# A change to a kernel

A Trainium2 kernel in raw Bass for eight cores. Each change is traced through the code before it is run; then its result is given, and at the end why.

## The inputs

From the reference program:

~~~python
kernel_name = 'mk_rec_standalone_d1_rec_r8_43b0fc'
~~~

The reference program's inputs, by name, type and shape, before any split over the cores:

~~~text
r_dense: float32 [2048, 13]
r_sparse_idx: int32 [2048, 26]
L0_rec_bias: float32 [1, 1]
L0_rec_emb_tables: float32 [26, 12500, 64]
L0_rec_lin_tables: float32 [26, 12500]
L0_rec_Wd: float32 [13, 64]
L0_rec_Wld: float32 [13, 1]
L0_rec_bld: float32 [1]
L0_rec_W1: float32 [1728, 1024]
L0_rec_W2: float32 [1024, 512]
L0_rec_W3: float32 [512, 256]
L0_rec_Wout: float32 [256, 1]
~~~

## The kernel

This version passes the check below.

~~~python
from contextlib import ExitStack
import concourse.bass as bass
from concourse import mybir
F32 = mybir.dt.float32
F32R = mybir.dt.float32r
I32 = mybir.dt.int32
BF16 = mybir.dt.bfloat16
ALU = mybir.AluOpType
ACT = mybir.ActivationFunctionType
AX = mybir.AxisListType
P = 128
CORES = 8
BATCH, FEATURES, VOCAB, DIM, ND = 2048 // CORES, 26, 12500, 64, 13
H1, H2, H3 = 1024, 512, 256
TILES = BATCH // P
ROW = DIM + 1
AUG = ND + 2
FPC = P // DIM
CHUNKS = FEATURES // FPC
PAIR = FPC * ROW
EMB = slice(1, 1 + P)
STEPS = TILES * CHUNKS
BANK = 512
HALVES = H1 // BANK
K2, K3 = H1 // P, H2 // P
PIECE = 2 * P
Q1, Q2 = H1 // PIECE, H2 // PIECE
XRING = 4
STAGES = 4
EARLY = 3
BLOCKS = [(0, 4), (4, 8), (8, 12), (12, 13)]
NB = len(BLOCKS)
PARTS = NB + 1
S_HIDDEN1 = CHUNKS
S_LAYER2 = CHUNKS + 1
S_FM = CHUNKS + 2
S_RELU2 = S_LAYER2 + K2
S_LAYER3 = S_RELU2 + 1
FM_SUM, FM_Y = 2, 4
def deepfm(nc, table, idx, dense_t, dense_w, w1, w2, w3, w_out, out):
    with ExitStack() as ctx:
        def sb(name, shape, dt):
            return ctx.enter_context(nc.sbuf_tensor(name, shape, dt))
        def sem(name):
            return ctx.enter_context(nc.semaphore(name))
        w0_sb = sb("w0_sb", [DIM, H1], F32)
        w1_hi, w1_lo = sb("w1_hi", [P, CHUNKS, H1], F32R), sb("w1_lo", [P, CHUNKS, H1], F32R)
        stage = sb("stage", [P, STAGES, H1], F32)
        w2_sb = sb("w2_sb", [P, K2, H2], F32)
        w3_sb = sb("w3_sb", [P, K3, H3], F32)
        wo = sb("wo", [P, H3], F32)
        raw_idx = sb("raw_idx", [P, TILES, FEATURES], I32)
        feature = sb("feature", [P, TILES, FEATURES], I32)
        table_of = sb("table_of", [P, TILES, FEATURES], F32)
        held_idx = sb("held_idx", [P, TILES, FEATURES], F32)
        rows = sb("rows", [P, TILES, FEATURES], I32)
        emb = sb("emb", [P, TILES, CHUNKS, PAIR], F32)
        ident = sb("ident", [P, P], F32)
        dense = sb("dense", [AUG, BATCH], F32)
        dw = sb("dw", [AUG, P + 1], F32)
        xd = sb("xd", [DIM, BATCH], F32)
        x_hi, x_lo = sb("x_hi", [P, XRING, P], F32R), sb("x_lo", [P, XRING, P], F32R)
        hidden1 = sb("hidden1", [P, TILES, H1], F32)
        hidden2 = sb("hidden2", [P, TILES, H2], F32)
        products = sb("products", [P, H3], F32)
        h1_t = sb("h1_t", [P, TILES, K2, P], F32)
        h2_t = sb("h2_t", [P, TILES, K3, P], F32)
        junk = sb("junk", [P, BANK], BF16)
        part = sb("part", [P, PARTS + 1, PAIR], F32)
        sum_pair = sb("sum_pair", [P, PAIR], F32)
        sum_e = sb("sum_e", [P, DIM], F32)
        linear = sb("linear", [P, TILES], F32)
        sq_parts = sb("sq_parts", [P, TILES, PARTS], F32)
        sq = sb("sq", [P, TILES], F32)
        sum_sq = sb("sum_sq", [P, TILES], F32)
        shallow = sb("shallow", [P, TILES], F32)
        deep = sb("deep", [P, TILES], F32)
        y = sb("y", [P, TILES], F32)
        acc1 = ctx.enter_context(nc.psum_tensor("acc1", [P, TILES, HALVES, BANK], F32))
        late = ctx.enter_context(nc.psum_tensor("late", [P, 2, BANK], F32))
        acc2, acc3 = late[:, 0, :], late[:, 1, :]
        tp = ctx.enter_context(nc.psum_tensor("tp", [P, 2, BANK], F32))
        tpd = tp[:, 1, :]
        s_idx, s_dense, s_wo = sem("idx_landed"), sem("dense_landed"), sem("wo_landed")
        s_w0, s_w2, s_w3 = sem("w0_landed"), sem("w2_landed"), sem("w3_landed")
        s_w1 = [sem(f"w1_landed{c}") for c in range(CHUNKS)]
        s_feature, s_ident, s_zero = sem("feature_numbered"), sem("ident_ready"), sem("part_zeroed")
        s_calc, s_rows = sem("rows_chain"), sem("rows_ready")
        s_chunk = [sem(f"chunk_landed{s}") for s in range(STEPS)]
        s_demb, s_xd, s_dpart = sem("dense_embedded"), sem("xd_ready"), sem("dense_sums_copied")
        s_t, s_xhi, s_xlo, s_xused = sem("transposed"), sem("x_hi_ready"), sem("x_lo_ready"), sem("x_used")
        s_whp, s_whi, s_wlo = sem("w1_hi_in_psum"), sem("w1_hi_ready"), sem("w1_lo_ready")
        s_sq, s_sums, s_fm = sem("squares_done"), sem("block_sums"), sem("fm_chain")
        s_l1, s_r1a, s_r1v = sem("l1_done"), sem("relu1_act"), sem("relu1_dve")
        s_t1, s_h1a, s_h1v = sem("h1_transposed"), sem("h1_copied_act"), sem("h1_copied_dve")
        s_l2, s_r2a, s_r2v = sem("l2_done"), sem("relu2_act"), sem("relu2_dve")
        s_t2, s_h2a, s_h2v = sem("h2_transposed"), sem("h2_copied_act"), sem("h2_copied_dve")
        s_shallow = sem("shallow_chain")
        s_l3, s_deep, s_y, s_out = sem("l3_done"), sem("deep_ready"), sem("y_ready"), sem("out_landed")
        def piece1_t(t, q):
            if t == 0:
                return acc1[:, 0, q // 2, (q % 2) * PIECE:(q % 2 + 1) * PIECE]
            return tp[:, q, 0:PIECE] if q < 2 else acc1[:, 0, q - 2, 0:PIECE]
        def piece2_t(t, r):
            return acc1[:, 0, r, 0:PIECE] if t == 0 else tp[:, r, 0:PIECE]
        def acc2_half(t, r):
            if t == 0:
                return acc2[:, r * PIECE:(r + 1) * PIECE]
            return (acc2 if r == 0 else acc3)[:, 0:PIECE]
        def acc3_of(t):
            return acc3[:, 0:H3] if t == 0 else acc1[:, 1, 0, 0:H3]
        def rounded(c):
            banks = acc1[:, 1, :, :] if c % 2 == 0 else late[:, :, :]
            return banks.rearrange("p h n -> p (h n)")
        def square_count(t, b):
            return TILES + (NB + 1) * t + b + 1
        def step_done(s):
            t, c = divmod(s, CHUNKS)
            if c == CHUNKS - 1:
                return s_l1, HALVES * (t + 1)
            return s_xused, s - t + 1
        block = ctx.enter_context(nc.Block())
        @block.sync
        def _(sp):
            sp.dma_start(raw_idx[:, :, :], idx.rearrange("(p t) f -> p t f", t=TILES)).then_inc(s_idx, 16)
            sp.dma_start(w0_sb[:, :], w1[0:DIM, :]).then_inc(s_w0, 16)
            w1_chunks = w1[DIM:, :].rearrange("(c p) n -> c p n", p=P)
            for c in range(CHUNKS):
                if c >= STAGES:
                    sp.wait_ge(s_whi, c - STAGES + 1)
                    sp.wait_ge(s_wlo, c - STAGES + 1)
                sp.dma_start(stage[:, c % STAGES, :], w1_chunks[c]).then_inc(s_w1[c], 16)
            sp.dma_start(w2_sb[:, :, :], w2.rearrange("(k p) n -> p k n", p=P)).then_inc(s_w2, 16)
            sp.dma_start(w3_sb[:, :, :], w3.rearrange("(k p) n -> p k n", p=P)).then_inc(s_w3, 16)
            sp.dma_start(wo[:, :], w_out.to_broadcast([P, H3])).then_inc(s_wo, 16)
            sp.wait_ge(s_y, TILES)
            sp.dma_start(out.rearrange("(p t) o -> p (t o)", t=TILES), y[:, :]).then_inc(s_out, 16)
            sp.wait_ge(s_out, 16)
        @block.gpsimd
        def _(pool):
            pool.iota(feature[:, :, :], pattern=[[0, TILES], [1, FEATURES]], base=0,
                      channel_multiplier=0).then_inc(s_feature, 1)
            pool.memset(ident[:, :], 0.0).then_inc(s_ident, 1)
            pool.wait_ge(s_ident, 1)
            pool.affine_select(out=ident[:, :], in_=ident[:, :], compare_op=ALU.not_equal, fill=1.0, base=0,
                               pattern=[[-1, P]], channel_multiplier=1).then_inc(s_ident, 1)
            pool.wait_ge(s_rows, 1)
            for s in range(STEPS):
                t, c = divmod(s, CHUNKS)
                for f in range(FPC):
                    row = rows[:, t, FPC * c + f:FPC * c + f + 1]
                    pool.indirect_dma_start(
                        out=emb[:, t, c, f * ROW:(f + 1) * ROW], out_offset=None, in_=table[:, :],
                        in_offset=bass.IndirectOffsetOnAxis(ap=row, axis=0)).then_inc(s_chunk[s], 16)
        @block.scalar
        def _(act):
            act.dma_start(dw[:, :], dense_w).then_inc(s_dense, 16)
            act.dma_start(dense[:, :], dense_t).then_inc(s_dense, 16)
            def square(before, x, total):
                if before > 0:
                    act.wait_ge(s_sq, before)
                shape = junk[:, 0:x.free_size()]
                if len(x.shape) == 3:
                    shape = shape.rearrange("p (c d) -> p c d", d=x.shape[2])
                nc.scalar.activation(shape, x, ACT.Square, accum_out=total).then_inc(s_sq, 1)
            def dense_squares():
                act.wait_ge(s_dpart, 1)
                for t in range(TILES):
                    square(t, part[:, t * PARTS, ROW:ROW + DIM], sq_parts[:, t, NB:NB + 1])
            def x_step(s):
                act.wait_ge(s_t, s + 1)
                if s >= XRING:
                    act.wait_ge(*step_done(s - XRING))
                nc.scalar.activation(x_hi[:, s % XRING, :], tp[:, s % 2, 0:P], ACT.Copy).then_inc(s_xhi, 1)
            def split_weights(c):
                act.wait_ge(s_w1[c], 16)
                if c >= 2:
                    act.wait_ge(s_wlo, c - 1)
                nc.scalar.activation(rounded(c).bitcast(F32R), stage[:, c % STAGES, :], ACT.Copy).then_inc(s_whp, 1)
                nc.scalar.activation(w1_hi[:, c, :], stage[:, c % STAGES, :], ACT.Copy).then_inc(s_whi, 1)
            def block_squares(s):
                t, c = divmod(s, CHUNKS)
                for b, (c0, c1) in enumerate(BLOCKS):
                    if c == c1 - 1:
                        for cc in range(c0, c1):
                            act.wait_ge(s_chunk[t * CHUNKS + cc], 16 * FPC)
                        square(square_count(t, b) - 1, emb[:, t, c0:c1, EMB], sq_parts[:, t, b:b + 1])
            def relu1(t):
                act.wait_ge(s_l1, HALVES * t + 1)
                for q in range(Q1 // 2):
                    nc.scalar.activation(hidden1[:, t, q * PIECE:(q + 1) * PIECE],
                                         acc1[:, t, 0, q * PIECE:(q + 1) * PIECE], ACT.Relu).then_inc(s_r1a, 1)
            def copy1(t):
                for q in range(Q1 // 2):
                    act.wait_ge(s_t1, Q1 * t + (Q1 // 2 if t == 0 else q + 1))
                    nc.scalar.activation(h1_t[:, t, 2 * q:2 * q + 2, :],
                                         piece1_t(t, q).rearrange("p (k n) -> p k n", n=P),
                                         ACT.Copy).then_inc(s_h1a, 1)
            def relu2(t):
                act.wait_ge(s_l2, 1 if t == 0 else 2)
                nc.scalar.activation(hidden2[:, t, 0:PIECE], acc2_half(t, 0), ACT.Relu).then_inc(s_r2a, 1)
            def copy2(t):
                act.wait_ge(s_t2, Q2 * t + 1)
                nc.scalar.activation(h2_t[:, t, 0:2, :], piece2_t(t, 0).rearrange("p (k n) -> p k n", n=P),
                                     ACT.Copy).then_inc(s_h2a, 1)
            def sum_squares(t):
                act.wait_ge(s_fm, FM_SUM * t + 2)
                square(square_count(t, NB) - 1, sum_e[:, :], sum_sq[:, t:t + 1])
            act.wait_ge(s_demb, 1)
            nc.scalar.activation(xd[:, :], tpd[0:DIM, 0:BATCH], ACT.Copy).then_inc(s_xd, 1)
            split_weights(0)
            dense_squares()
            for c in range(1, EARLY):
                split_weights(c)
            for s in range(STEPS):
                x_step(s)
                if s + EARLY < CHUNKS:
                    split_weights(s + EARLY)
                if s == S_HIDDEN1:
                    relu1(0)
                    copy1(0)
                if s == S_RELU2:
                    relu2(0)
                    copy2(0)
                block_squares(s)
                if s == S_FM:
                    sum_squares(0)
            relu1(1)
            copy1(1)
            sum_squares(1)
            relu2(1)
            copy2(1)
        @block.vector
        def _(dve):
            def number_rows():
                nc.vector.scalar_tensor_tensor(table_of[:, :, :], raw_idx[:, :, :], 0.0, feature[:, :, :],
                                               ALU.is_lt, ALU.add).then_inc(s_calc, 1)
                nc.vector.tensor_scalar(held_idx[:, :, :], raw_idx[:, :, :], float(VOCAB - 1), float(-VOCAB), ALU.min,
                                        ALU.max).then_inc(s_calc, 1)
                dve.wait_ge(s_calc, 2)
                nc.vector.scalar_tensor_tensor(rows[:, :, :], table_of[:, :, :], float(VOCAB), held_idx[:, :, :],
                                               ALU.mult, ALU.add).then_inc(s_rows, 1)
            def rest(lo, whole, hi):
                return nc.vector.tensor_tensor(lo, whole, hi, ALU.subtract)
            def split_weights(c):
                dve.wait_ge(s_whp, c + 1)
                rest(w1_lo[:, c, :], stage[:, c % STAGES, :], rounded(c)).then_inc(s_wlo, 1)
            def x_step(s):
                dve.wait_ge(s_xhi, s + 1)
                rest(x_lo[:, s % XRING, :], tp[:, s % 2, 0:P],
                     x_hi[:, s % XRING, :].bitcast(F32)).then_inc(s_xlo, 1)
            def block_sums(s):
                t, c = divmod(s, CHUNKS)
                for b, (c0, c1) in enumerate(BLOCKS):
                    if c == c1 - 1:
                        for cc in range(c0, c1):
                            dve.wait_ge(s_chunk[t * CHUNKS + cc], 16 * FPC)
                        if t > 0:
                            dve.wait_ge(s_fm, FM_SUM * t)
                        nc.vector.tensor_reduce(part[:, 1 + b, :], emb[:, t, c0:c1, :].rearrange("p c d -> p d c"),
                                                AX.X, ALU.add).then_inc(s_sums, 1)
            def relu1(t):
                dve.wait_ge(s_l1, HALVES * t + 2)
                for q in range(Q1 // 2, Q1):
                    at = (q - Q1 // 2) * PIECE
                    nc.vector.tensor_scalar_max(hidden1[:, t, q * PIECE:(q + 1) * PIECE],
                                                acc1[:, t, 1, at:at + PIECE], 0.0).then_inc(s_r1v, 1)
            def copy1(t):
                for q in range(Q1 // 2, Q1):
                    dve.wait_ge(s_t1, Q1 * t + (Q1 if t == 0 else q + 1))
                    nc.vector.tensor_copy(h1_t[:, t, 2 * q:2 * q + 2, :],
                                          piece1_t(t, q).rearrange("p (k n) -> p k n", n=P)).then_inc(s_h1v, 1)
            def relu2(t):
                if t == 0:
                    dve.wait_ge(s_r2a, 1)
                else:
                    dve.wait_ge(s_l2, 3)
                nc.vector.tensor_scalar_max(hidden2[:, t, PIECE:2 * PIECE], acc2_half(t, 1), 0.0).then_inc(s_r2v, 1)
            def copy2(t):
                dve.wait_ge(s_t2, Q2 * t + 2)
                nc.vector.tensor_copy(h2_t[:, t, 2:4, :],
                                      piece2_t(t, 1).rearrange("p (k n) -> p k n", n=P)).then_inc(s_h2v, 1)
            def fm_sums(t):
                dve.wait_ge(s_sums, NB * (t + 1))
                dve.wait_ge(s_zero, 1)
                if t > 0:
                    dve.wait_ge(s_shallow, FM_Y * t)
                nc.vector.tensor_reduce(sum_pair[:, :], part[:, t:t + PARTS, :].rearrange("p n d -> p d n"),
                                        AX.X, ALU.add).then_inc(s_fm, 1)
                dve.wait_ge(s_fm, FM_SUM * t + 1)
                if t > 0:
                    dve.wait_ge(s_sq, square_count(0, NB))
                nc.vector.tensor_tensor(sum_e[:, :], sum_pair[:, 1:1 + DIM], sum_pair[:, ROW:ROW + DIM],
                                        ALU.add).then_inc(s_fm, 1)
            def fm_out(t):
                at = slice(t, t + 1)
                dve.wait_ge(s_sq, square_count(t, NB))
                nc.vector.tensor_reduce(sq[:, at], sq_parts[:, t, :], AX.X, ALU.add).then_inc(s_shallow, 1)
                nc.vector.tensor_tensor(linear[:, at], sum_pair[:, 0:1], sum_pair[:, PAIR - 1:PAIR],
                                        ALU.add).then_inc(s_shallow, 1)
                dve.wait_ge(s_shallow, FM_Y * t + 2)
                nc.vector.tensor_tensor(sq[:, at], sum_sq[:, at], sq[:, at], ALU.subtract).then_inc(s_shallow, 1)
                dve.wait_ge(s_shallow, FM_Y * t + 3)
                nc.vector.scalar_tensor_tensor(shallow[:, at], sq[:, at], 0.5, linear[:, at], ALU.mult,
                                               ALU.add).then_inc(s_shallow, 1)
            def layer4(t):
                dve.wait_ge(s_l3, t + 1)
                if t == 0:
                    dve.wait_ge(s_wo, 16)
                else:
                    dve.wait_ge(s_deep, t)
                nc.vector.scalar_tensor_tensor(products[:, :], acc3_of(t), 0.0, wo[:, :], ALU.max, ALU.mult,
                                               accum_out=deep[:, t:t + 1]).then_inc(s_deep, 1)
                dve.wait_ge(s_deep, t + 1)
                dve.wait_ge(s_shallow, FM_Y * (t + 1))
                nc.vector.tensor_tensor(y[:, t:t + 1], deep[:, t:t + 1], shallow[:, t:t + 1],
                                        ALU.add).then_inc(s_y, 1)
            nc.vector.memset(part[:, 0:PARTS + 1:PARTS, 0:ROW], 0.0).then_inc(s_zero, 1)
            dve.wait_ge(s_feature, 1)
            dve.wait_ge(s_idx, 16)
            number_rows()
            dve.wait_ge(s_xd, 1)
            nc.vector.tensor_copy(
                part[:, 0:PARTS + 1:PARTS, ROW:PAIR],
                tpd[:, BATCH:BATCH + TILES * ROW].rearrange("p (t d) -> p t d", d=ROW)).then_inc(s_dpart, 1)
            for c in range(EARLY):
                split_weights(c)
            for s in range(STEPS):
                x_step(s)
                if s + EARLY < CHUNKS:
                    split_weights(s + EARLY)
                if s == S_HIDDEN1:
                    relu1(0)
                    copy1(0)
                if s == S_RELU2:
                    relu2(0)
                    copy2(0)
                if s == S_LAYER3 + 1:
                    layer4(0)
                block_sums(s)
                if s == S_FM - 1:
                    fm_sums(0)
                if s == S_FM + 1:
                    fm_out(0)
            relu1(1)
            copy1(1)
            fm_sums(1)
            fm_out(1)
            relu2(1)
            copy2(1)
            layer4(1)
        @block.tensor
        def _(pe):
            def embed_dense():
                pe.wait_ge(s_dense, 32)
                nc.tensor.matmul(tpd[0:DIM, 0:BATCH], dw[:, 0:DIM], dense[:, :], start=True, stop=True)
                for t in range(TILES):
                    at = BATCH + t * ROW
                    last = nc.tensor.matmul(tpd[:, at:at + ROW], dense[:, t * P:(t + 1) * P], dw[:, DIM:P + 1],
                                            start=True, stop=True)
                last.then_inc(s_demb, 1)
            def dense_products(t):
                for half in range(HALVES):
                    nc.tensor.matmul(acc1[:, t, half, :], xd[:, t * P:(t + 1) * P],
                                     w0_sb[:, half * BANK:(half + 1) * BANK], start=True, stop=False,
                                     skip_group_check=True)
            def transpose_chunk(s):
                t, c = divmod(s, CHUNKS)
                pe.wait_ge(s_chunk[s], 16 * FPC)
                if s == 1:
                    pe.wait_ge(s_dpart, 1)
                if s >= 2:
                    pe.wait_ge(s_xlo, s - 1)
                nc.tensor.transpose(tp[:, s % 2, 0:P], emb[:, t, c, EMB], ident[:, :]).then_inc(s_t, 1)
            def chunk_product(s, x, w, half, stop=False):
                t, c = divmod(s, CHUNKS)
                return nc.tensor.matmul(acc1[:, t, half, :], x[:, s % XRING, :],
                                        w[:, c, half * BANK:(half + 1) * BANK],
                                        start=False, stop=stop, skip_group_check=True)
            def step(s):
                for half in range(HALVES):
                    chunk_product(s, x_hi, w1_hi, half)
                beside(s)
                transpose_chunk(s + 1)
                if s < CHUNKS:
                    pe.wait_ge(s_wlo, s + 1)
                for half in range(HALVES):
                    chunk_product(s, x_hi, w1_lo, half)
                pe.wait_ge(s_xlo, s + 1)
                for half in range(HALVES):
                    last = chunk_product(s, x_lo, w1_hi, half)
                last.then_inc(s_xused, 1)
            def last_step(s):
                if s < CHUNKS:
                    pe.wait_ge(s_wlo, s + 1)
                for half in range(HALVES):
                    for w in (w1_hi, w1_lo):
                        chunk_product(s, x_hi, w, half)
                    if half == 0:
                        if s + 1 < STEPS:
                            transpose_chunk(s + 1)
                        pe.wait_ge(s_xlo, s + 1)
                    chunk_product(s, x_lo, w1_hi, half, True).then_inc(s_l1, 1)
            def transpose1(t, q):
                if t == 0:
                    pe.wait_ge(s_r1a, Q1 // 2)
                    pe.wait_ge(s_r1v, Q1 // 2)
                elif q < Q1 // 2:
                    pe.wait_ge(s_r1a, Q1 // 2 * t + q + 1)
                else:
                    pe.wait_ge(s_r1v, Q1 // 2 * t + q - Q1 // 2 + 1)
                    pe.wait_ge(s_h2a, 1)
                    pe.wait_ge(s_h2v, 1)
                for k in range(2):
                    at = q * PIECE + k * P
                    last = nc.tensor.transpose(piece1_t(t, q)[:, k * P:(k + 1) * P], hidden1[:, t, at:at + P],
                                               ident[:, :])
                last.then_inc(s_t1, 1)
            def h1_ready(t, k):
                q = k // 2
                if q < Q1 // 2:
                    pe.wait_ge(s_h1a, Q1 // 2 * t + q + 1)
                else:
                    pe.wait_ge(s_h1v, Q1 // 2 * t + q - Q1 // 2 + 1)
            def layer2_first(k):
                h1_ready(0, k)
                if k == 0:
                    pe.wait_ge(s_w2, 16)
                last = nc.tensor.matmul(acc2[:, :], h1_t[:, 0, k, :], w2_sb[:, k, :], start=k == 0, stop=k == K2 - 1)
                if k == K2 - 1:
                    last.then_inc(s_l2, 1)
            def layer2_second(r):
                for k in range(K2):
                    h1_ready(1, k)
                    last = nc.tensor.matmul(acc2_half(1, r), h1_t[:, 1, k, :],
                                            w2_sb[:, k, r * PIECE:(r + 1) * PIECE], start=k == 0, stop=k == K2 - 1)
                last.then_inc(s_l2, 1)
            def transpose2(t, r):
                if r == 0:
                    pe.wait_ge(s_r2a, t + 1)
                else:
                    pe.wait_ge(s_r2v, t + 1)
                for k in range(2):
                    at = r * PIECE + k * P
                    last = nc.tensor.transpose(piece2_t(t, r)[:, k * P:(k + 1) * P], hidden2[:, t, at:at + P],
                                               ident[:, :])
                last.then_inc(s_t2, 1)
            def layer3(t, r):
                if r == 0:
                    pe.wait_ge(s_h2a, t + 1)
                else:
                    pe.wait_ge(s_h2v, t + 1)
                if t == 0 and r == 0:
                    pe.wait_ge(s_w3, 16)
                for k in (2 * r, 2 * r + 1):
                    last = nc.tensor.matmul(acc3_of(t), h2_t[:, t, k, :], w3_sb[:, k, :], start=k == 0,
                                            stop=k == K3 - 1)
                if r == Q2 - 1:
                    last.then_inc(s_l3, 1)
            def beside(s):
                if s == S_HIDDEN1:
                    for q in range(Q1):
                        transpose1(0, q)
                if S_LAYER2 <= s < S_LAYER2 + K2:
                    layer2_first(s - S_LAYER2)
                if s == S_RELU2:
                    for r in range(Q2):
                        transpose2(0, r)
                if s == S_LAYER3:
                    for r in range(Q2):
                        layer3(0, r)
            embed_dense()
            pe.wait_ge(s_w0, 16)
            pe.wait_ge(s_xd, 1)
            dense_products(0)
            pe.wait_ge(s_ident, 2)
            transpose_chunk(0)
            for s in range(STEPS):
                if s == CHUNKS:
                    dense_products(1)
                pe.wait_ge(s_xhi, s + 1)
                if s < CHUNKS:
                    pe.wait_ge(s_whi, s + 1)
                if s % CHUNKS == CHUNKS - 1:
                    last_step(s)
                else:
                    step(s)
            for q in range(Q1):
                transpose1(1, q)
            pe.wait_ge(s_deep, 1)
            layer2_second(0)
            layer2_second(1)
            transpose2(1, 0)
            transpose2(1, 1)
            layer3(1, 0)
            layer3(1, 1)
def kernel(**inputs):
    import numpy as np
    import concourse.bacc as bacc
    from concourse.bass_utils import run_bass_kernel_spmd as run
    a = {k: np.asarray(v) for k, v in inputs.items()}
    emb, lin = a["L0_rec_emb_tables"], a["L0_rec_lin_tables"]
    table = np.empty((FEATURES, VOCAB, ROW), np.float32)
    table[0::2, :, 0], table[0::2, :, 1:] = lin[0::2], emb[0::2]
    table[1::2, :, :DIM], table[1::2, :, DIM] = emb[1::2], lin[1::2]
    table = table.reshape(-1, ROW)
    ones = np.ones((CORES * BATCH, AUG - ND), np.float32)
    x = np.concatenate([a["r_dense"], ones], axis=1).reshape(CORES, P, TILES, AUG)
    dense_t = x.transpose(0, 3, 2, 1).reshape(CORES, AUG, BATCH)
    dense_w = np.zeros((AUG, 2 * DIM + 1), np.float32)
    dense_w[:ND, 0:DIM] = a["L0_rec_Wd"]
    dense_w[:ND, DIM:2 * DIM] = a["L0_rec_Wd"]
    dense_w[:ND, 2 * DIM:] = a["L0_rec_Wld"]
    dense_w[ND, 2 * DIM] = a["L0_rec_bld"][0]
    dense_w[ND + 1, 2 * DIM] = a["L0_rec_bias"][0, 0]
    idx = a["r_sparse_idx"].reshape(CORES, BATCH, FEATURES)
    shared = {"dense_w": dense_w, "w1": a["L0_rec_W1"], "w2": a["L0_rec_W2"], "w3": a["L0_rec_W3"],
              "w_out": a["L0_rec_Wout"].reshape(1, H3)}
    cores = [{k: np.ascontiguousarray(v) for k, v in
              {"table": table, "idx": idx[i], "dense_t": dense_t[i], **shared}.items()} for i in range(CORES)]
    nc = bacc.Bacc("TRN2", target_bir_lowering=False, num_devices=CORES)
    args = [nc.dram_tensor(k, v.shape, mybir.dt.from_np(v.dtype), kind="ExternalInput").ap()
            for k, v in cores[0].items()]
    out = nc.dram_tensor("y_out", (BATCH, 1), F32, kind="ExternalOutput").ap()
    deepfm(nc, *args, out)
    results = run(nc, cores, core_ids=list(range(CORES))).results
    return np.concatenate([r["y_out"] for r in results], axis=0)
~~~

## The check

Each version is built for the chip and then run in the instruction-level simulator with its race detector on. The run must end, and the outputs must be finite and agree with the reference within bounds. A version can fail by a data race, a semaphore race, a deadlock, NaN or inf, wrong values, a read of memory that it has not written, or a refusal by the build. The simulator fills memory that was never written with NaN and refuses most reads of bytes that still belong to an earlier tile.

## Change 1, to the kernel above

~~~diff
--- before.py
+++ after.py
@@ -28,14 +28,18 @@
 XRING = 4
 STAGES = 4
 EARLY = 3
+SLOTS = 14
+UNITS_W2, UNIT_W3, UNITS = CHUNKS, CHUNKS + 4, CHUNKS + 5
 BLOCKS = [(0, 4), (4, 8), (8, 12), (12, 13)]
 NB = len(BLOCKS)
 PARTS = NB + 1
 S_HIDDEN1 = CHUNKS
-S_LAYER2 = CHUNKS + 1
+S_LAYER2 = CHUNKS + 2
 S_FM = CHUNKS + 2
 S_RELU2 = S_LAYER2 + K2
 S_LAYER3 = S_RELU2 + 1
+SPLIT_WITH = {n - EARLY: n for n in range(EARLY, SLOTS)}
+SPLIT_WITH.update({CHUNKS + 1 + n - SLOTS: n for n in range(SLOTS, UNITS)})
 FM_SUM, FM_Y = 2, 4
 def deepfm(nc, table, idx, dense_t, dense_w, w1, w2, w3, w_out, out):
     with ExitStack() as ctx:
@@ -44,10 +48,8 @@
         def sem(name):
             return ctx.enter_context(nc.semaphore(name))
         w0_sb = sb("w0_sb", [DIM, H1], F32)
-        w1_hi, w1_lo = sb("w1_hi", [P, CHUNKS, H1], F32R), sb("w1_lo", [P, CHUNKS, H1], F32R)
+        w_hi, w_lo = sb("w_hi", [P, SLOTS, H1], F32R), sb("w_lo", [P, SLOTS, H1], F32R)
         stage = sb("stage", [P, STAGES, H1], F32)
-        w2_sb = sb("w2_sb", [P, K2, H2], F32)
-        w3_sb = sb("w3_sb", [P, K3, H3], F32)
         wo = sb("wo", [P, H3], F32)
         raw_idx = sb("raw_idx", [P, TILES, FEATURES], I32)
         feature = sb("feature", [P, TILES, FEATURES], I32)
@@ -63,8 +65,8 @@
         hidden1 = sb("hidden1", [P, TILES, H1], F32)
         hidden2 = sb("hidden2", [P, TILES, H2], F32)
         products = sb("products", [P, H3], F32)
-        h1_t = sb("h1_t", [P, TILES, K2, P], F32)
-        h2_t = sb("h2_t", [P, TILES, K3, P], F32)
+        h1_hi, h1_lo = sb("h1_hi", [P, K2, P], F32R), sb("h1_lo", [P, K2, P], F32R)
+        h2_hi, h2_lo = sb("h2_hi", [P, K3, P], F32R), sb("h2_lo", [P, K3, P], F32R)
         junk = sb("junk", [P, BANK], BF16)
         part = sb("part", [P, PARTS + 1, PAIR], F32)
         sum_pair = sb("sum_pair", [P, PAIR], F32)
@@ -82,19 +84,19 @@
         tp = ctx.enter_context(nc.psum_tensor("tp", [P, 2, BANK], F32))
         tpd = tp[:, 1, :]
         s_idx, s_dense, s_wo = sem("idx_landed"), sem("dense_landed"), sem("wo_landed")
-        s_w0, s_w2, s_w3 = sem("w0_landed"), sem("w2_landed"), sem("w3_landed")
-        s_w1 = [sem(f"w1_landed{c}") for c in range(CHUNKS)]
+        s_w0 = sem("w0_landed")
+        s_w = [sem(f"w_landed{n}") for n in range(UNITS)]
         s_feature, s_ident, s_zero = sem("feature_numbered"), sem("ident_ready"), sem("part_zeroed")
         s_calc, s_rows = sem("rows_chain"), sem("rows_ready")
         s_chunk = [sem(f"chunk_landed{s}") for s in range(STEPS)]
         s_demb, s_xd, s_dpart = sem("dense_embedded"), sem("xd_ready"), sem("dense_sums_copied")
         s_t, s_xhi, s_xlo, s_xused = sem("transposed"), sem("x_hi_ready"), sem("x_lo_ready"), sem("x_used")
-        s_whp, s_whi, s_wlo = sem("w1_hi_in_psum"), sem("w1_hi_ready"), sem("w1_lo_ready")
+        s_whp, s_whi, s_wlo = sem("w_hi_in_psum"), sem("w_hi_ready"), sem("w_lo_ready")
         s_sq, s_sums, s_fm = sem("squares_done"), sem("block_sums"), sem("fm_chain")
         s_l1, s_r1a, s_r1v = sem("l1_done"), sem("relu1_act"), sem("relu1_dve")
-        s_t1, s_h1a, s_h1v = sem("h1_transposed"), sem("h1_copied_act"), sem("h1_copied_dve")
+        s_t1, s_h1hi, s_h1lo = sem("h1_transposed"), sem("h1_hi_ready"), sem("h1_lo_ready")
         s_l2, s_r2a, s_r2v = sem("l2_done"), sem("relu2_act"), sem("relu2_dve")
-        s_t2, s_h2a, s_h2v = sem("h2_transposed"), sem("h2_copied_act"), sem("h2_copied_dve")
+        s_t2, s_h2hi, s_h2lo = sem("h2_transposed"), sem("h2_hi_ready"), sem("h2_lo_ready")
         s_shallow = sem("shallow_chain")
         s_l3, s_deep, s_y, s_out = sem("l3_done"), sem("deep_ready"), sem("y_ready"), sem("out_landed")
         def piece1_t(t, q):
@@ -109,9 +111,20 @@
             return (acc2 if r == 0 else acc3)[:, 0:PIECE]
         def acc3_of(t):
             return acc3[:, 0:H3] if t == 0 else acc1[:, 1, 0, 0:H3]
-        def rounded(c):
-            banks = acc1[:, 1, :, :] if c % 2 == 0 else late[:, :, :]
-            return banks.rearrange("p h n -> p (h n)")
+        def landed(n):
+            return stage[:, n % STAGES, :]
+        def rounded(n):
+            if n >= SLOTS:
+                return [(slice(h * BANK, (h + 1) * BANK), acc3[:, :]) for h in range(HALVES)]
+            banks = acc1[:, 1, :, :] if n % 2 == 0 else late[:, :, :]
+            return [(slice(0, H1), banks.rearrange("p h n -> p (h n)"))]
+        def parts_before(n):
+            return n if n <= SLOTS else SLOTS + HALVES * (n - SLOTS)
+        def w2_at(w, k, a, b):
+            at = k % 2 * H2
+            return w[:, (UNITS_W2 + k // 2) % SLOTS, at + a:at + b]
+        def w3_at(w, k):
+            return w[:, UNIT_W3 % SLOTS, k * H3:(k + 1) * H3]
         def square_count(t, b):
             return TILES + (NB + 1) * t + b + 1
         def step_done(s):
@@ -125,14 +138,21 @@
             sp.dma_start(raw_idx[:, :, :], idx.rearrange("(p t) f -> p t f", t=TILES)).then_inc(s_idx, 16)
             sp.dma_start(w0_sb[:, :], w1[0:DIM, :]).then_inc(s_w0, 16)
             w1_chunks = w1[DIM:, :].rearrange("(c p) n -> c p n", p=P)
-            for c in range(CHUNKS):
-                if c >= STAGES:
-                    sp.wait_ge(s_whi, c - STAGES + 1)
-                    sp.wait_ge(s_wlo, c - STAGES + 1)
-                sp.dma_start(stage[:, c % STAGES, :], w1_chunks[c]).then_inc(s_w1[c], 16)
-            sp.dma_start(w2_sb[:, :, :], w2.rearrange("(k p) n -> p k n", p=P)).then_inc(s_w2, 16)
-            sp.dma_start(w3_sb[:, :, :], w3.rearrange("(k p) n -> p k n", p=P)).then_inc(s_w3, 16)
-            sp.dma_start(wo[:, :], w_out.to_broadcast([P, H3])).then_inc(s_wo, 16)
+            w2_units = w2.rearrange("(u k p) n -> u p k n", p=P, k=2)
+            for n in range(UNITS):
+                if n >= STAGES:
+                    sp.wait_ge(s_whp, parts_before(n - STAGES + 1))
+                    sp.wait_ge(s_wlo, parts_before(n - STAGES + 1))
+                if n < CHUNKS:
+                    sp.dma_start(landed(n), w1_chunks[n]).then_inc(s_w[n], 16)
+                elif n < UNIT_W3:
+                    sp.dma_start(landed(n).rearrange("p (k n) -> p k n", n=H2),
+                                 w2_units[n - UNITS_W2]).then_inc(s_w[n], 16)
+                else:
+                    sp.dma_start(landed(n).rearrange("p (k n) -> p k n", n=H3),
+                                 w3.rearrange("(k p) n -> p k n", p=P)).then_inc(s_w[n], 16)
+                if n == UNITS_W2:
+                    sp.dma_start(wo[:, :], w_out.to_broadcast([P, H3])).then_inc(s_wo, 16)
             sp.wait_ge(s_y, TILES)
             sp.dma_start(out.rearrange("(p t) o -> p (t o)", t=TILES), y[:, :]).then_inc(s_out, 16)
             sp.wait_ge(s_out, 16)
@@ -172,12 +192,19 @@
                 if s >= XRING:
                     act.wait_ge(*step_done(s - XRING))
                 nc.scalar.activation(x_hi[:, s % XRING, :], tp[:, s % 2, 0:P], ACT.Copy).then_inc(s_xhi, 1)
-            def split_weights(c):
-                act.wait_ge(s_w1[c], 16)
-                if c >= 2:
-                    act.wait_ge(s_wlo, c - 1)
-                nc.scalar.activation(rounded(c).bitcast(F32R), stage[:, c % STAGES, :], ACT.Copy).then_inc(s_whp, 1)
-                nc.scalar.activation(w1_hi[:, c, :], stage[:, c % STAGES, :], ACT.Copy).then_inc(s_whi, 1)
+            def split_weights(n):
+                act.wait_ge(s_w[n], 16)
+                if n >= SLOTS:
+                    act.wait_ge(*step_done(CHUNKS + n - SLOTS))
+                for i, (at, bank) in enumerate(rounded(n)):
+                    if n == SLOTS and i == 0:
+                        act.wait_ge(s_wlo, SLOTS)
+                    elif n >= SLOTS:
+                        act.wait_ge(s_wlo, parts_before(n) + i)
+                    elif n >= 2:
+                        act.wait_ge(s_wlo, n - 1)
+                    nc.scalar.activation(w_hi[:, n % SLOTS, at], landed(n)[:, at], ACT.Copy).then_inc(s_whi, 1)
+                    nc.scalar.activation(bank.bitcast(F32R), landed(n)[:, at], ACT.Copy).then_inc(s_whp, 1)
             def block_squares(s):
                 t, c = divmod(s, CHUNKS)
                 for b, (c0, c1) in enumerate(BLOCKS):
@@ -191,18 +218,24 @@
                     nc.scalar.activation(hidden1[:, t, q * PIECE:(q + 1) * PIECE],
                                          acc1[:, t, 0, q * PIECE:(q + 1) * PIECE], ACT.Relu).then_inc(s_r1a, 1)
             def copy1(t):
-                for q in range(Q1 // 2):
-                    act.wait_ge(s_t1, Q1 * t + (Q1 // 2 if t == 0 else q + 1))
-                    nc.scalar.activation(h1_t[:, t, 2 * q:2 * q + 2, :],
+                if t > 0:
+                    act.wait_ge(s_l2, t)
+                for q in range(Q1):
+                    act.wait_ge(s_t1, Q1 * t + q + 1)
+                    nc.scalar.activation(h1_hi[:, 2 * q:2 * q + 2, :],
                                          piece1_t(t, q).rearrange("p (k n) -> p k n", n=P),
-                                         ACT.Copy).then_inc(s_h1a, 1)
+                                         ACT.Copy).then_inc(s_h1hi, 1)
             def relu2(t):
                 act.wait_ge(s_l2, 1 if t == 0 else 2)
                 nc.scalar.activation(hidden2[:, t, 0:PIECE], acc2_half(t, 0), ACT.Relu).then_inc(s_r2a, 1)
             def copy2(t):
-                act.wait_ge(s_t2, Q2 * t + 1)
-                nc.scalar.activation(h2_t[:, t, 0:2, :], piece2_t(t, 0).rearrange("p (k n) -> p k n", n=P),
-                                     ACT.Copy).then_inc(s_h2a, 1)
+                if t > 0:
+                    act.wait_ge(s_l3, t)
+                for r in range(Q2):
+                    act.wait_ge(s_t2, Q2 * t + r + 1)
+                    nc.scalar.activation(h2_hi[:, 2 * r:2 * r + 2, :],
+                                         piece2_t(t, r).rearrange("p (k n) -> p k n", n=P),
+                                         ACT.Copy).then_inc(s_h2hi, 1)
             def sum_squares(t):
                 act.wait_ge(s_fm, FM_SUM * t + 2)
                 square(square_count(t, NB) - 1, sum_e[:, :], sum_sq[:, t:t + 1])
@@ -214,8 +247,8 @@
                 split_weights(c)
             for s in range(STEPS):
                 x_step(s)
-                if s + EARLY < CHUNKS:
-                    split_weights(s + EARLY)
+                if s in SPLIT_WITH:
+                    split_weights(SPLIT_WITH[s])
                 if s == S_HIDDEN1:
                     relu1(0)
                     copy1(0)
@@ -242,9 +275,10 @@
                                                ALU.mult, ALU.add).then_inc(s_rows, 1)
             def rest(lo, whole, hi):
                 return nc.vector.tensor_tensor(lo, whole, hi, ALU.subtract)
-            def split_weights(c):
-                dve.wait_ge(s_whp, c + 1)
-                rest(w1_lo[:, c, :], stage[:, c % STAGES, :], rounded(c)).then_inc(s_wlo, 1)
+            def split_weights(n):
+                for i, (at, bank) in enumerate(rounded(n)):
+                    dve.wait_ge(s_whp, parts_before(n) + i + 1)
+                    rest(w_lo[:, n % SLOTS, at], landed(n)[:, at], bank).then_inc(s_wlo, 1)
             def x_step(s):
                 dve.wait_ge(s_xhi, s + 1)
                 rest(x_lo[:, s % XRING, :], tp[:, s % 2, 0:P],
@@ -266,10 +300,11 @@
                     nc.vector.tensor_scalar_max(hidden1[:, t, q * PIECE:(q + 1) * PIECE],
                                                 acc1[:, t, 1, at:at + PIECE], 0.0).then_inc(s_r1v, 1)
             def copy1(t):
-                for q in range(Q1 // 2, Q1):
-                    dve.wait_ge(s_t1, Q1 * t + (Q1 if t == 0 else q + 1))
-                    nc.vector.tensor_copy(h1_t[:, t, 2 * q:2 * q + 2, :],
-                                          piece1_t(t, q).rearrange("p (k n) -> p k n", n=P)).then_inc(s_h1v, 1)
+                for q in range(Q1):
+                    dve.wait_ge(s_h1hi, Q1 * t + q + 1)
+                    pair = slice(2 * q, 2 * q + 2)
+                    rest(h1_lo[:, pair, :], piece1_t(t, q).rearrange("p (k n) -> p k n", n=P),
+                         h1_hi[:, pair, :].bitcast(F32)).then_inc(s_h1lo, 1)
             def relu2(t):
                 if t == 0:
                     dve.wait_ge(s_r2a, 1)
@@ -277,9 +312,11 @@
                     dve.wait_ge(s_l2, 3)
                 nc.vector.tensor_scalar_max(hidden2[:, t, PIECE:2 * PIECE], acc2_half(t, 1), 0.0).then_inc(s_r2v, 1)
             def copy2(t):
-                dve.wait_ge(s_t2, Q2 * t + 2)
-                nc.vector.tensor_copy(h2_t[:, t, 2:4, :],
-                                      piece2_t(t, 1).rearrange("p (k n) -> p k n", n=P)).then_inc(s_h2v, 1)
+                for r in range(Q2):
+                    dve.wait_ge(s_h2hi, Q2 * t + r + 1)
+                    pair = slice(2 * r, 2 * r + 2)
+                    rest(h2_lo[:, pair, :], piece2_t(t, r).rearrange("p (k n) -> p k n", n=P),
+                         h2_hi[:, pair, :].bitcast(F32)).then_inc(s_h2lo, 1)
             def fm_sums(t):
                 dve.wait_ge(s_sums, NB * (t + 1))
                 dve.wait_ge(s_zero, 1)
@@ -327,8 +364,8 @@
                 split_weights(c)
             for s in range(STEPS):
                 x_step(s)
-                if s + EARLY < CHUNKS:
-                    split_weights(s + EARLY)
+                if s in SPLIT_WITH:
+                    split_weights(SPLIT_WITH[s])
                 if s == S_HIDDEN1:
                     relu1(0)
                     copy1(0)
@@ -379,28 +416,28 @@
                                         start=False, stop=stop, skip_group_check=True)
             def step(s):
                 for half in range(HALVES):
-                    chunk_product(s, x_hi, w1_hi, half)
+                    chunk_product(s, x_hi, w_hi, half)
                 beside(s)
                 transpose_chunk(s + 1)
                 if s < CHUNKS:
                     pe.wait_ge(s_wlo, s + 1)
                 for half in range(HALVES):
-                    chunk_product(s, x_hi, w1_lo, half)
+                    chunk_product(s, x_hi, w_lo, half)
                 pe.wait_ge(s_xlo, s + 1)
                 for half in range(HALVES):
-                    last = chunk_product(s, x_lo, w1_hi, half)
+                    last = chunk_product(s, x_lo, w_hi, half)
                 last.then_inc(s_xused, 1)
             def last_step(s):
                 if s < CHUNKS:
                     pe.wait_ge(s_wlo, s + 1)
                 for half in range(HALVES):
-                    for w in (w1_hi, w1_lo):
+                    for w in (w_hi, w_lo):
                         chunk_product(s, x_hi, w, half)
                     if half == 0:
                         if s + 1 < STEPS:
                             transpose_chunk(s + 1)
                         pe.wait_ge(s_xlo, s + 1)
-                    chunk_product(s, x_lo, w1_hi, half, True).then_inc(s_l1, 1)
+                    chunk_product(s, x_lo, w_hi, half, True).then_inc(s_l1, 1)
             def transpose1(t, q):
                 if t == 0:
                     pe.wait_ge(s_r1a, Q1 // 2)
@@ -409,32 +446,29 @@
                     pe.wait_ge(s_r1a, Q1 // 2 * t + q + 1)
                 else:
                     pe.wait_ge(s_r1v, Q1 // 2 * t + q - Q1 // 2 + 1)
-                    pe.wait_ge(s_h2a, 1)
-                    pe.wait_ge(s_h2v, 1)
+                    pe.wait_ge(s_h2lo, Q2)
                 for k in range(2):
                     at = q * PIECE + k * P
                     last = nc.tensor.transpose(piece1_t(t, q)[:, k * P:(k + 1) * P], hidden1[:, t, at:at + P],
                                                ident[:, :])
                 last.then_inc(s_t1, 1)
-            def h1_ready(t, k):
-                q = k // 2
-                if q < Q1 // 2:
-                    pe.wait_ge(s_h1a, Q1 // 2 * t + q + 1)
-                else:
-                    pe.wait_ge(s_h1v, Q1 // 2 * t + q - Q1 // 2 + 1)
-            def layer2_first(k):
-                h1_ready(0, k)
-                if k == 0:
-                    pe.wait_ge(s_w2, 16)
-                last = nc.tensor.matmul(acc2[:, :], h1_t[:, 0, k, :], w2_sb[:, k, :], start=k == 0, stop=k == K2 - 1)
+            def three_products(acc, hi, lo, w, k, first, last):
+                nc.tensor.matmul(acc, hi[:, k, :], w(w_hi, k), start=first, stop=False)
+                nc.tensor.matmul(acc, hi[:, k, :], w(w_lo, k), start=False, stop=False)
+                return nc.tensor.matmul(acc, lo[:, k, :], w(w_hi, k), start=False, stop=last)
+            def layer2(t, acc, cols, k):
+                if t == 0:
+                    pe.wait_ge(s_whi, parts_before(UNITS_W2 + k // 2 + 1))
+                    pe.wait_ge(s_wlo, parts_before(UNITS_W2 + k // 2 + 1))
+                pe.wait_ge(s_h1lo, Q1 * t + k // 2 + 1)
+                last = three_products(acc, h1_hi, h1_lo, lambda w, k: w2_at(w, k, *cols), k, k == 0, k == K2 - 1)
                 if k == K2 - 1:
                     last.then_inc(s_l2, 1)
+            def layer2_first(k):
+                layer2(0, acc2[:, :], (0, H2), k)
             def layer2_second(r):
                 for k in range(K2):
-                    h1_ready(1, k)
-                    last = nc.tensor.matmul(acc2_half(1, r), h1_t[:, 1, k, :],
-                                            w2_sb[:, k, r * PIECE:(r + 1) * PIECE], start=k == 0, stop=k == K2 - 1)
-                last.then_inc(s_l2, 1)
+                    layer2(1, acc2_half(1, r), (r * PIECE, (r + 1) * PIECE), k)
             def transpose2(t, r):
                 if r == 0:
                     pe.wait_ge(s_r2a, t + 1)
@@ -446,15 +480,12 @@
                                                ident[:, :])
                 last.then_inc(s_t2, 1)
             def layer3(t, r):
-                if r == 0:
-                    pe.wait_ge(s_h2a, t + 1)
-                else:
-                    pe.wait_ge(s_h2v, t + 1)
                 if t == 0 and r == 0:
-                    pe.wait_ge(s_w3, 16)
+                    pe.wait_ge(s_whi, parts_before(UNITS))
+                    pe.wait_ge(s_wlo, parts_before(UNITS))
+                pe.wait_ge(s_h2lo, Q2 * t + r + 1)
                 for k in (2 * r, 2 * r + 1):
-                    last = nc.tensor.matmul(acc3_of(t), h2_t[:, t, k, :], w3_sb[:, k, :], start=k == 0,
-                                            stop=k == K3 - 1)
+                    last = three_products(acc3_of(t), h2_hi, h2_lo, w3_at, k, k == 0, k == K3 - 1)
                 if r == Q2 - 1:
                     last.then_inc(s_l3, 1)
             def beside(s):
~~~

### Trace

1. Hunks in order.
 - Constants: `SLOTS = 14`, units 13..17 for w2 and w3, `S_LAYER2` 14→15, `SPLIT_WITH`.
 - SBUF: `w_hi`/`w_lo` [P,14,1024] replace `w1_hi`/`w1_lo`; `w2_sb` and `w3_sb` go; `h1_hi`/`h1_lo`, `h2_hi`/`h2_lo` (F32R, no tile axis) replace `h1_t`, `h2_t`.
 - Semaphores: `s_w` (18), `s_h1hi`, `s_h1lo`, `s_h2hi`, `s_h2lo`.
 - Helpers: `rounded` uses bank `acc3` in halves from unit 14; `parts_before`, `w2_at`, `w3_at`.
 - SP: one loop of 18 loads through `stage`.
 - ACT and DVE: `split_weights`, `copy1`, `copy2` now give hi on ACT and rest on DVE.
 - PE: three products per k in layers 2 and 3, with new waits.

2. Space. The slots grow by 2 × 4096 B per partition, `w2_sb` gives back 16384 and `w3_sb` 4096. The hi/lo pairs equal the old `h1_t` and `h2_t` sizes. The total falls by 12288 B, so it fits.

3. Schedule. `SPLIT_WITH` maps s=0..10 to n=3..13 and s=14..17 to n=14..17. Layer 2 runs at s=15..22, `S_RELU2`=23, `S_LAYER3`=24, and `layer4(0)` on DVE at s=25. Step 24 is an ordinary `step`, so `beside(24)` runs. All indices lie below 26.

4. Slot reuse: does unit 14 overwrite slot 0 while PE still needs chunk 0? ACT waits `step_done(13)`, which is (s_xused, 13). The increments come from steps 0..11 and then 13, so 13 means step 13, tile 1 chunk 0, is finished. Units 15, 16 and 17 wait for steps 14, 15 and 16 and reuse slots 1, 2 and 3. DVE writes `w_lo` only after `s_whp`, issued on ACT behind that wait. Closed.

5. Staging: for n=4 SP waits `s_whp` 1 and `s_wlo` 1; for n=17 `parts_before(14)`=14 on both. The `w_hi` copy reads the stage before the `s_whp` copy on ACT; does a whp count cover it? The Trainium skill's PSUM page states that ScalarE's queue is strict FIFO, and the increment sits on the later ACT instruction. The order rests on that statement.

6. PSUM banks of the split. Unit 12 uses `acc1[:,1]`, and `last_step(12)` waits `s_wlo` 13 before `dense_products(1)`. Unit 13 uses `late`; ACT waits `s_wlo` 12, which frees unit 11. Unit 14 part 0 waits 14 and part 1 waits 15; unit 15 waits 16 and 17; unit 17 waits 20 and 21. `layer2_first(0)` at s=15 writes `acc2` after `s_wlo` 14. The bank `acc3` is next written by layer 3 after `s_wlo` 22. These banks are ordered.

7. Weights of layer 2: k=0,1 read slot 13, k=2,3 slot 0, k=4,5 slot 1, k=6,7 slot 2. The waits are 14, 16, 18, 20 on both semaphores, equal to whole units finished. Layer 3 reads slot 3 after 22. Each column range lies inside 1024. Every matmul pairs F32R with F32R, and each `rest` has at most one PSUM input. Legal.

8. Deadlock: ACT at s=14 waits for step 13 of PE. Step 13 needs `s_xhi` 14, issued earlier by ACT, the four transposes after `relu1(0)`, and `s_xlo` 14 from DVE before its `copy1`. ACT `copy1(0)` waits `s_t1`, DVE waits `s_h1hi`, and PE waits for neither until layer 2 at step 15. No cycle.

9. `copy1(0)`. The old ACT line waited `Q1 // 2 if t == 0`, that is `s_t1` ≥ 2, and the old DVE line waited 4. The new ACT line is `act.wait_ge(s_t1, Q1 * t + q + 1)`. At t=0 the values are 1, 2, 3, 4. `piece1_t(0, q)` is `acc1[:, 0, q // 2, (q % 2) * PIECE:...]`, so q=0 and q=1 share bank 0 at columns 0..255 and 256..511, while q=2 and q=3 share bank 1.

10. Does anything hold PE back between q=0 and q=1? `transpose1(0, q)` waits only `s_r1a` 2 and `s_r1v` 2, both already met after q=0. PE therefore issues the q=1 transposes into bank 0 directly after the increment to 1. On that same value ACT starts reading bank 0 columns 0..255. All 128 partitions, so all quadrants, are common to both. The bytes are disjoint, but the PSUM page of the Trainium skill says that two engines in one bank and quadrant collide at different addresses too. Nothing orders these two.

11. Does DVE collide as well? DVE waits `s_h1hi` 1 and then reads `piece1_t(0, 0)` in bank 0. ACT meanwhile goes on to q=1 with `s_t1` 2, also bank 0. ACT never waits on `s_h1lo`, so this is a second unordered pair; the skill page counts reads against reads. Bank 1 repeats both for q=2 and q=3.

12. Tile 1 in the same function: q=0,1 are `tp` banks 0 and 1, q=2,3 are `acc1[:,0,0]` and `acc1[:,0,1]`, four separate banks. ACT and DVE run one piece apart, in different banks. The fault belongs to tile 0.

13. `copy2`: pieces for tile 0 are banks `acc1[:,0,0]` and `acc1[:,0,1]`, for tile 1 `tp` 0 and 1, one bank per piece. The buffer reuse of `h1_hi` waits `s_l2` 1 and that of `h2_hi` waits `s_l3` 1, with the lo halves behind the hi. `transpose1(1, q≥2)` waits `s_h2lo` 2, which covers the ACT reads through the DVE chain. Ordered.

14. Weighing: slots, counts and deadlock close. The remaining fault is the pair of tile 0 pieces sharing a bank while PE writes, ACT reads and DVE reads without order. PE's next transposes follow at once, so the overlap is expected on the ordinary schedule. The values written would be right apart from the collision, so the forecast is a PSUM bank conflict, met at step 13.

Verdict before the run: it fails with a data race (chance of passing: 8 in 100).

### Result

The version failed with a data race.

~~~text
PsumBankConflict: PSUM bank conflict (core 0): Activation READ(acc1) and the earlier PE WRITE(acc1) both use PSUM bank 0, partitions 0-31, and nothing orders them: the earlier instruction is PE instruction #105 and engine Activation is only synchronized with PE instructions through #103.
Prior Instruction I-934 :  PE Matmult out=[dt.float32@acc1_set+384:[[2048, 128], [1, 128]]] in=[dt.float32@ident_set:[[128, 128], [1, 128]], dt.float32@hidden1_set+384:[[2048, 128], [1, 128]]] start_tensor_calc=True stop_tensor_calc=True is_transpose=True tile_size=(128, 128) tile_position=(0, 0)  update:S[h1_transposed]++1
Current Instruction I-396 : ACT Activation wait:S[h1_transposed]>=1 out=[dt.float32r@h1_hi_set:[[1024, 128], [1, 256]]] in=[dt.float32@acc1_set:[[2048, 128], [1, 256]], 0, 1, 0] func=ActivationFunctionType.Copy  update:S[h1_hi_ready]++1
~~~

## Trying a fix

Steps 10 and 11 found this fault. Activation's `I-396`, released by `h1_transposed` ≥ 1, reads `acc1` bank 0, while `I-934`, PE #105, writes columns from 384 there; Activation is synchronized only through #103. Repair needs whole-bank transpose waits and ordered ACT/DVE reads in both banks.

~~~diff
--- before.py
+++ after.py
@@ -222,5 +222,10 @@
                     act.wait_ge(s_l2, t)
                 for q in range(Q1):
-                    act.wait_ge(s_t1, Q1 * t + q + 1)
+                    if t == 0:
+                        act.wait_ge(s_t1, 2 * (q // 2 + 1))
+                        if q % 2 == 1:
+                            act.wait_ge(s_h1lo, q)
+                    else:
+                        act.wait_ge(s_t1, Q1 * t + q + 1)
                     nc.scalar.activation(h1_hi[:, 2 * q:2 * q + 2, :],
                                          piece1_t(t, q).rearrange("p (k n) -> p k n", n=P),
~~~

Tile 0 waits for `s_t1` 2, 2, 4, 4, so PE has finished a bank before ACT reads it. Waits for `s_h1lo` 1 and 3 put DVE's read of an even piece before ACT's read of its neighbour. DVE needs only earlier `s_h1hi` counts and PE issues all four transposes without these copies, so no cycle appears. No space is added. The remaining risk is a hidden fault in the new weight units or layers 2 and 3. Chance of passing: 88 in 100.

The patched version passed the check.

The pass fits the code, in which the new waits order ACT with PE and DVE in both banks; no run tested the `s_h1lo` wait alone, and the patched version was not run on a chip. The patch cures the fault and keeps the hi/lo split. It gives up DVE's remainder of an even piece overlapping ACT's copy of the next. The forecast's "all four transposes" is false: four pieces make eight transposes.

## Why change 1 failed

The deciding rule is the PSUM page's of the Trainium skill: accesses of two engines need an order by bank × quadrant, disjoint bytes included.

In the passing kernel's `copy1(0)`, ACT waited for 2 and read only bank 0; DVE waited for 4 and read only bank 1.

A run on a chip would be harmed if the accesses overlap: the PSUM page measures `PSUM_COLLISION` with status 1004 and wrong reads for such pairs. This kernel on a chip: not run.

The trace in hindsight. The forecast was right; steps 9 and 10 decided it. Step 11's second pair, DVE against ACT in one bank, follows from the code but is not named by the message; the patched version orders it too.

Step 7, "Every matmul pairs F32R with F32R", is false: `dense_products` pairs the F32 `xd` and `w0_sb`.

Step 8, "the four transposes", is false: four pieces with `for k in range(2)` make eight.

Step 12, "one piece apart", is false: ACT never waits on `s_h1lo` in the failing version, so the gap is not fixed; the four banks of tile 1 still differ.

The patched version's pass supports the closures on slots, deadlock and build in the simulator.

To carry over. When a change makes a copy wait per piece, or gives both engines every piece, map each piece to its PSUM bank and check that no other engine's access to that bank and quadrant is left unordered, even at disjoint columns.
